# A change to a kernel

A Trainium2 kernel in raw Bass. Each change is traced through the code before it is run; then its result is given, and at the end why.

## The inputs

The reference program's inputs, by name, type and shape:

~~~text
L0_attn_hidden_states: float32 [4, 1024, 256]
L0_attn_in_proj_w: float32 [4, 1024, 256]
L0_attn_conv_w: float32 [4, 512, 4]
L0_attn_conv_b: float32 [4, 512]
L0_attn_x_proj_w: float32 [4, 48, 512]
L0_attn_dt_proj_w: float32 [4, 512, 16]
L0_attn_dt_proj_b: float32 [4, 512]
L0_attn_A_log: float32 [4, 512, 16]
L0_attn_D_param: float32 [4, 512]
L0_attn_out_proj_w: float32 [4, 256, 512]
L0_attn_norm_w: float32 [4, 256]
L0_attn_norm_f_w: float32 [256]
L0_ffn_w1_w: float32 [1024, 256]
L0_ffn_w1_s: float32 [1024]
L0_ffn_w2_w: float32 [1024, 256]
L0_ffn_w2_s: float32 [1024]
L0_ffn_h1_w: float32 [1024, 1024]
L0_ffn_h1_s: float32 [1024]
L0_ffn_h2_w: float32 [1024, 1024]
L0_ffn_h2_s: float32 [1024]
L0_ffn_w3_w: float32 [256, 1024]
L0_ffn_w3_s: float32 [256]
~~~

## The kernel

This version passes the check below. Parts that the changes do not touch are left out, as marked.

~~~python
from contextlib import ExitStack
import concourse.bass as bass
from concourse import mybir
ALU = mybir.AluOpType
ACT = mybir.ActivationFunctionType
F32 = mybir.dt.float32
P = 128
BATCH, LENGTH, DIM = 4, 1024, 256
LAYERS, STATES, TAPS = 4, 16, 4
INNER = 2 * DIM
RANK = DIM // 16
HIDDEN = 1024
EPS = 1e-5
TOK = 512
NT = TOK // P
DC = DIM // P
EC = INNER // P
HC = HIDDEN // P
HALVES = LENGTH // TOK
GROUP = 4
NG = STATES // GROUP
STEPS = NG * EC
XD = RANK + 2 * STATES
PAIR = 2
ROUNDS = BATCH * LAYERS
PER_PAIR = PAIR * LAYERS
SLOTS = ROUNDS + (BATCH // PAIR) * PAIR
V_NORM = 0
V_CONV = V_NORM + DC
V_CBIAS = V_CONV + EC * TAPS
V_DTBIAS = V_CBIAS + EC
V_SKIP = V_DTBIAS + EC
V_ALL = V_SKIP + EC
def past(count):
    return not isinstance(count, int) or count > 0
def slot_of(rnd):
    return rnd + PAIR * (rnd // PER_PAIR)
def layer_of(rnd):
    return (rnd % PER_PAIR) // PAIR
def rows(slot, half):
    return bass.ds(slot * LENGTH + half * TOK, TOK)
def tokens_view(dram_rows):
    return dram_rows.rearrange("(t p) d -> p t d", p=P)
# ... lines 44 to 48 left out
def normalise_input(nc, x, residual):
    units = BATCH * HALVES
    with ExitStack() as ctx:
        def sb(name, shape):
            return ctx.enter_context(nc.sbuf_tensor(name, shape, F32))
        def sem(name):
            return ctx.enter_context(nc.semaphore(name))
# ... lines 56 to 59 left out
        var = [sb(f"pre_var{h}", [P, NT]) for h in range(2)]
        root = [sb(f"pre_root{h}", [P, NT]) for h in range(2)]
        rstd = [sb(f"pre_rstd{h}", [P, NT]) for h in range(2)]
        loaded = [sem(f"pre_loaded{h}") for h in range(2)]
# ... lines 64 to 66 left out
        var_done = sem("pre_var_done")
        root_done = sem("pre_root_done")
        rstd_done = sem("pre_rstd_done")
        y_done = sem("pre_y_done")
        block = ctx.enter_context(nc.Block())
        @block.sync
        def _(sp):
            for u in range(units):
                h = u % 2
                if u >= 2:
                    sp.wait_ge(y_done, NT * (u - 1))
                sp.dma_start(xin[h][:], tokens_view(x[bass.ds(u * TOK, TOK), :])).then_inc(loaded[h], 16)
        @block.gpsimd
        def _(pool):
            for u in range(units):
                h = u % 2
                seq, half = u // HALVES, u % HALVES
                slot = slot_of(PER_PAIR * (seq // PAIR) + seq % PAIR)
                pool.wait_ge(y_done, NT * (u + 1))
                pool.dma_start(tokens_view(residual[rows(slot, half), :]), yout[h][:]).then_inc(stored[h], 16)
            for h in range(2):
                pool.wait_ge(stored[h], 16 * (units // 2))
        @block.scalar
        def _(act):
            for u in range(units):
                h = u % 2
                act.wait_ge(var_done, u + 1)
                act.activation(root[h][:], var[h][:], ACT.Sqrt).then_inc(root_done, 1)
        @block.vector
        def _(dve):
            for u in range(units):
                h = u % 2
                dve.wait_ge(loaded[h], 16 * (u // 2 + 1))
                for t in range(NT):
                    dve.bn_stats(stats[h][:, t, :], xin[h][:, t, :]).then_inc(stats_done, 1)
# ... lines 102 to 105 left out
                if u >= 2:
                    dve.wait_ge(root_done, u - 1)
                dve.tensor_scalar(var[h][:], moments[h][:, :, 1], EPS, None, ALU.add).then_inc(var_done, 1)
                dve.wait_ge(root_done, u + 1)
                dve.reciprocal(rstd[h][:], root[h][:]).then_inc(rstd_done, 1)
                dve.wait_ge(rstd_done, u + 1)
                if u >= 2:
                    dve.wait_ge(stored[h], 16 * (u // 2))
                for t in range(NT):
                    dve.tensor_scalar(yout[h][:, t, :], xin[h][:, t, :], moments[h][:, t, 0:1],
                                      rstd[h][:, t:t + 1], ALU.subtract, ALU.mult).then_inc(y_done, 1)
def mamba_layers(nc, residual, w_in, w_x, w_dt, w_out, vectors, a_log):
    with ExitStack() as ctx:
        def sb(name, shape):
            return ctx.enter_context(nc.sbuf_tensor(name, shape, F32))
        def sem(name):
            return ctx.enter_context(nc.semaphore(name))
# ... lines 123 to 156 left out
        ysum = [ctx.enter_context(nc.psum_tensor(f"ysum{c}", [P, TOK], F32)) for c in range(EC)]
        pq = [ctx.enter_context(nc.psum_tensor(f"pq{i}", [P, TOK], F32)) for i in range(2)]
        pp = [ctx.enter_context(nc.psum_tensor(f"pp{i}", [P, TOK], F32)) for i in range(2)]
# ... lines 160 to 171 left out
        scan_done, hlast_saved, hc_made = sem("scan_done"), sem("hlast_saved"), sem("hc_made")
# ... lines 173 to 177 left out
        block = ctx.enter_context(nc.Block())
# ... lines 179 to 209 left out
            def store(j, h):
                w = 2 * j + h
                sp.wait_ge(r_made, 2 * (w + 1))
                sp.dma_start(tokens_view(residual[rows(slot_of(j) + PAIR, h), :]), r_c[:]).then_inc(r_stored, 16)
            def stage(j, h, first=False, last=False):
                u = 2 * j + h
                if not first:
                    load_rc(j + h - 1, 1 - h)
                if not last:
                    load_ra(j + h, 1 - h)
                if h == 1 and not last:
                    load_alog(j + 1)
                if not first:
                    store(j + h - 1, 1 - h)
                if h == 0:
                    if not first:
                        sp.wait_ge(out_full, 2 * u)
                    sp.dma_start(wout[:], w_out[layer_of(j)].rearrange("(c p) d -> p c d", p=P)).then_inc(wout_loaded, 16)
                    if not isinstance(j, int) or j + 1 < ROUNDS:
                        load_prep_weights(j + 1)
# ... lines 230 to 713 left out
        def _(pool):
            def normalise(j, h):
                v = 2 * j + h
                pool.wait_ge(sq_made, NT * (v + 1))
                if past(v):
                    pool.wait_ge(hn_made, v)
                pool.tensor_tensor(msq[:], sq[:], per_dim[:], ALU.mult).then_inc(rs_made, 1)
                pool.wait_ge(rs_made, 3 * v + 1)
                pool.tensor_tensor(msq[:], msq[:], eps[:], ALU.add).then_inc(rs_made, 1)
                pool.wait_ge(rs_made, 3 * v + 2)
                pool.tensor_tensor(rs[:], msq[:], neg_half[:], ALU.pow).then_inc(rs_made, 1)
                pool.wait_ge(rs_made, 3 * v + 3)
                pool.tensor_tensor(r_a[:], r_a[:], rs[:].rearrange("p (t a) -> p t a", a=1).to_broadcast([P, NT, DIM]),
                                   ALU.mult).then_inc(hn_made, 1)
# ... lines 728 to 737 left out
            def inject(u, h, k):
# ... lines 739 to 745 left out
                pool.tensor_tensor(hx[c][:], dtu[h][:, c:c + 1, :].to_broadcast([P, GROUP, TOK]), b_all[g % 2][:],
                                   ALU.mult).then_inc(inject_made, 1)
            def stage(j, h, first=False, last=False):
                u = 2 * j + h
                jv, hv = j + h, 1 - h
                for k in range(STEPS):
                    inject(u, h, k)
                    if not last:
                        if k == 2:
                            normalise(jv, hv)
                        if k == 3:
                            lead(jv, hv)
            make_identity(pool, ident, ident_made)
            for tile, value in ((neg_half, -0.5), (eps, EPS), (per_dim, 1.0 / DIM), (zeros, 0.0)):
                pool.memset(tile[:], value).then_inc(ident_made, 1)
            pool.wait_ge(ident_made, 6)
            normalise(0, 0)
# ... lines 763 to 770 left out
def feed_forward(nc, x, residual, norm_f, w1, w2, h1, h2, w3, scales, w3_scale, out):
    units = BATCH * HALVES
    LN_ATT, LN_IN, LN_OUT = range(3)
    GATE, UP, MID1, MID2 = range(4)
    with ExitStack() as ctx:
        def sb(name, shape):
            return ctx.enter_context(nc.sbuf_tensor(name, shape, F32))
        def psum(name):
            return ctx.enter_context(nc.psum_tensor(name, [P, TOK], F32))
        def sem(name):
            return ctx.enter_context(nc.semaphore(name))
# ... lines 782 to 784 left out
        w1_sb = sb("w1_sb", [P, DC, HIDDEN])
        w2_sb = sb("w2_sb", [P, DC, HIDDEN])
        h1_sb = sb("h1_sb", [P, HC, HIDDEN])
        h2_sb = sb("h2_sb", [P, HC, HIDDEN])
        w3_sb = sb("w3_sb", [P, HC, DIM])
        sc_sb = sb("sc_sb", [P, 4, HC])
# ... lines 791 to 797 left out
        yT = sb("f_yT", [P, DC, TOK])
        ha = sb("f_ha", [P, HC, TOK])
        hb = sb("f_hb", [P, HC, TOK])
        hc = sb("f_hc", [P, HC, TOK])
# ... lines 802 to 807 left out
        var = [sb(f"f_var{i}", [P, NT]) for i in range(3)]
        rstd = [sb(f"f_rstd{i}", [P, NT]) for i in range(3)]
        pm = [psum(f"pm{i}") for i in range(4)]
        pt = [psum(f"pt{i}") for i in range(2)]
        po = [psum(f"po{i}") for i in range(2)]
        made = sem("f_made")
        w12_loaded, h1_loaded, h2_loaded, w3_loaded = (sem(f"f_{n}_loaded") for n in ("w12", "h1", "h2", "w3"))
        small_loaded = sem("f_small_loaded")
# ... lines 816 to 823 left out
        yT_full, yT_made = sem("f_yT_full"), sem("f_yT_made")
        gate_full, up_full, mid1_full, mid2_full = (sem(f"f_{n}_full") for n in ("gate", "up", "mid1", "mid2"))
        silu_made, ha_made, hb_made, hc_made = (sem(f"f_{n}_made") for n in ("silu", "ha", "hb", "hc"))
        o_full, o_scaled, o_normed, o_made = (sem(f"f_{n}") for n in ("o_full", "o_scaled", "o_normed", "o_made"))
        block = ctx.enter_context(nc.Block())
        def res_rows(u):
# ... lines 830 to 833 left out
        def _(sp):
            def load(u):
                if past(u):
                    sp.wait_ge(x1_made, u)
                sp.dma_start(r_in[:], tokens_view(residual[res_rows(u), :])).then_inc(r_loaded, 16)
                sp.dma_start(x_in[:], tokens_view(x[bass.ds(u * TOK, TOK), :])).then_inc(x_loaded, 16)
            def store(u):
                sp.wait_ge(o_made, u + 1)
                sp.dma_start(tokens_view(out[bass.ds(u * TOK, TOK), :]), o_sb[:]).then_inc(out_stored, 16)
            load(0)
            sp.dma_start(w1_sb[:], w1.rearrange("(c p) o -> p c o", p=P)).then_inc(w12_loaded, 16)
            sp.dma_start(w2_sb[:], w2.rearrange("(c p) o -> p c o", p=P)).then_inc(w12_loaded, 16)
            sp.dma_start(h1_sb[:], h1.rearrange("(c p) o -> p c o", p=P)).then_inc(h1_loaded, 16)
            sp.dma_start(h2_sb[:], h2.rearrange("(c p) o -> p c o", p=P)).then_inc(h2_loaded, 16)
            sp.dma_start(w3_sb[:], w3.rearrange("(c p) o -> p c o", p=P)).then_inc(w3_loaded, 16)
# ... lines 849 to 853 left out
            store(units - 1)
            sp.wait_ge(out_stored, 16 * units)
        @block.tensor
        def _(pe):
            def transposes(u):
                pe.wait_ge(y_made, NT * (u + 1))
                if past(u):
                    pe.wait_ge(yT_made, DC * u)
                for c in range(DC):
                    for t in range(NT):
                        i = pe.transpose(pt[c][:, t * P:(t + 1) * P], y[:, t, c * P:(c + 1) * P], ident[:])
                    i.then_inc(yT_full, 1)
            def gated_layers(u):
                pe.wait_ge(yT_made, DC * (u + 1))
                pe.wait_ge(w12_loaded, 32)
                for o in range(HC):
                    gate, up = pm[2 * o % 4], pm[(2 * o + 1) % 4]
                    if o >= 2:
                        pe.wait_ge(ha_made, HC * u + o - 2 + 1)
                    elif past(u):
                        pe.wait_ge(hc_made, HC * u)
                    for w_sb, tile, full in ((w1_sb, gate, gate_full), (w2_sb, up, up_full)):
                        for k in range(DC):
                            i = pe.matmul(tile[:], w_sb[:, k, o * P:(o + 1) * P], yT[:, k, :],
                                          start=(k == 0), stop=(k == DC - 1))
                        i.then_inc(full, 1)
            def middle_layer(u, w_sb, loaded, src, src_made, out_taken, full):
                pe.wait_ge(src_made, HC * (u + 1))
                pe.wait_ge(loaded, 16)
                for o in range(HC):
                    if o >= 4:
                        pe.wait_ge(out_taken, HC * u + o - 4 + 1)
                    for k in range(HC):
                        i = pe.matmul(pm[o % 4][:], w_sb[:, k, o * P:(o + 1) * P], src[:, k, :],
                                      start=(k == 0), stop=(k == HC - 1))
                    i.then_inc(full, 1)
            def last_layer(u):
                pe.wait_ge(hc_made, HC * (u + 1))
                pe.wait_ge(w3_loaded, 16)
                if past(u):
                    pe.wait_ge(o_scaled, 2 * u)
                for half in range(2):
                    for t in range(2):
                        tok = (2 * half + t) * P
                        for k in range(HC):
                            i = pe.matmul(po[half][:, t * DIM:(t + 1) * DIM], hc[:, k, tok:tok + P], w3_sb[:, k, :],
                                          start=(k == 0), stop=(k == HC - 1))
                    i.then_inc(o_full, 1)
            def unit(u, last=False):
                gated_layers(u)
                middle_layer(u, h1_sb, h1_loaded, ha, ha_made, hb_made, mid1_full)
                if not last:
                    transposes(u + 1)
                middle_layer(u, h2_sb, h2_loaded, hb, hb_made, hc_made, mid2_full)
                last_layer(u)
            pe.wait_ge(made, 2)
            transposes(0)
            with pe.Fori(0, units - 1) as u:
                unit(u)
            unit(units - 1, last=True)
        @block.scalar
        def _(act):
            def squares(u):
                act.wait_ge(r_loaded, 16 * (u + 1))
                if past(u):
                    act.wait_ge(yT_full, DC * u)
                    act.wait_ge(msq_made, 2 * u)
                for t in range(NT):
                    act.activation(y[:, t, :], r_in[:, t, :], ACT.Square,
                                   accum_out=sq[:, t:t + 1]).then_inc(sq_made, 1)
            def take_yT(u):
                if past(u):
                    act.wait_ge(up_full, HC * u)
                for c in range(DC):
                    act.wait_ge(yT_full, DC * u + c + 1)
                    act.activation(yT[:, c, :], pt[c][:], ACT.Copy).then_inc(yT_made, 1)
            def unit(u, last=False):
                if past(u):
                    act.wait_ge(mid1_full, HC * u)
                for o in range(HC):
                    act.wait_ge(gate_full, HC * u + o + 1)
                    act.activation(ha[:, o, :], pm[2 * o % 4][:], ACT.Silu,
                                   scale=sc_sb[:, GATE, o:o + 1]).then_inc(silu_made, 1)
                if not last:
                    squares(u + 1)
                if past(u):
                    act.wait_ge(mid2_full, HC * u)
                for o in range(HC):
                    act.wait_ge(mid1_full, HC * u + o + 1)
                    act.activation(hb[:, o, :], pm[o % 4][:], ACT.Gelu,
                                   scale=sc_sb[:, MID1, o:o + 1]).then_inc(hb_made, 1)
                if not last:
                    take_yT(u + 1)
                if past(u):
                    act.wait_ge(o_full, 2 * u)
                for o in range(HC):
                    act.wait_ge(mid2_full, HC * u + o + 1)
                    act.activation(hc[:, o, :], pm[o % 4][:], ACT.Gelu,
                                   scale=sc_sb[:, MID2, o:o + 1]).then_inc(hc_made, 1)
            act.dma_start(nf_sb[:], norm_f.rearrange("(a d) -> a d", a=1).to_broadcast([P, DIM])).then_inc(small_loaded, 16)
            act.dma_start(s3_sb[:], w3_scale.rearrange("(a d) -> a d", a=1).to_broadcast([P, DIM])).then_inc(small_loaded, 16)
            act.dma_start(sc_sb[:], scales).then_inc(small_loaded, 16)
            squares(0)
            take_yT(0)
            act.wait_ge(small_loaded, 48)
            with act.Fori(0, units - 1) as u:
                unit(u)
            unit(units - 1, last=True)
        @block.vector
        def _(dve):
            def moments(u, which, src):
                for t in range(NT):
                    dve.bn_stats(stats[which][:, t, :], src[:, t, :]).then_inc(stats_made[which], 1)
                dve.wait_ge(stats_made[which], NT * (u + 1))
                dve.tensor_copy(spare[:], s3_sb[:, 0:1])
                for t in range(NT):
                    dve.bn_aggr(mom[which][:, t, :], stats[which][:, t, :]).then_inc(mom_made[which], 1)
                dve.wait_ge(mom_made[which], NT * (u + 1))
                dve.tensor_scalar(var[which][:], mom[which][:, :, 1], EPS, None, ALU.add).then_inc(var_made[which], 1)
            def normalise(u, which, src, dst, done):
                dve.wait_ge(rstd_made[which], u + 1)
                for t in range(NT):
                    dve.tensor_scalar(dst[:, t, :], src[:, t, :], mom[which][:, t, 0:1], rstd[which][:, t:t + 1],
                                      ALU.subtract, ALU.mult).then_inc(done, 1)
            def prepare(u):
                dve.wait_ge(rms_made, u + 1)
                for t in range(NT):
                    dve.scalar_tensor_tensor(out=r_in[:, t, :], in0=r_in[:, t, :], scalar=rms[:, t:t + 1],
                                             in1=nf_sb[:], op0=ALU.mult, op1=ALU.mult).then_inc(att_scaled, 1)
                dve.wait_ge(att_scaled, NT * (u + 1))
                moments(u, LN_ATT, r_in)
                normalise(u, LN_ATT, r_in, r_in, att_normed)
                dve.wait_ge(att_normed, NT * (u + 1))
                dve.wait_ge(x_loaded, 16 * (u + 1))
                dve.tensor_tensor(x1_next[:], x_in[:], r_in[:], ALU.add).then_inc(x1_made, 1)
                dve.wait_ge(x1_made, u + 1)
                moments(u, LN_IN, x1_next)
                normalise(u, LN_IN, x1_next, y, y_made)
            def gated(u):
                for o in range(HC):
                    dve.wait_ge(silu_made, HC * u + o + 1)
                    dve.wait_ge(up_full, HC * u + o + 1)
                    dve.scalar_tensor_tensor(out=ha[:, o, :], in0=pm[(2 * o + 1) % 4][:],
                                             scalar=sc_sb[:, UP, o:o + 1], in1=ha[:, o, :],
                                             op0=ALU.mult, op1=ALU.mult).then_inc(ha_made, 1)
            def close(u):
                if past(u):
                    dve.wait_ge(out_stored, 16 * u)
                for half in range(2):
                    dve.wait_ge(o_full, 2 * u + half + 1)
                    dve.tensor_tensor(o_sb[:, 2 * half:2 * half + 2, :],
                                      po[half][:].rearrange("p (t d) -> p t d", d=DIM),
                                      s3_sb[:].rearrange("p (a d) -> p a d", a=1).to_broadcast([P, 2, DIM]),
                                      ALU.mult).then_inc(o_scaled, 1)
                dve.wait_ge(o_scaled, 2 * (u + 1))
                moments(u, LN_OUT, o_sb)
                normalise(u, LN_OUT, o_sb, o_sb, o_normed)
                dve.wait_ge(o_normed, NT * (u + 1))
                dve.tensor_tensor(o_sb[:], o_sb[:], x1[:], ALU.add).then_inc(o_made, 1)
            def move_x1(u):
                if past(u):
                    dve.wait_ge(o_made, u)
                dve.tensor_copy(x1[:], x1_next[:]).then_inc(x1_moved, 1)
                dve.wait_ge(x1_moved, u + 1)
            def unit(u, first=False, last=False):
                gated(u)
                if not first:
                    close(u - 1)
                move_x1(u)
                if not last:
                    prepare(u + 1)
            dve.wait_ge(small_loaded, 48)
            prepare(0)
            unit(0, first=True)
            with dve.Fori(1, units - 1) as u:
                unit(u)
            unit(units - 1, last=True)
            close(units - 1)
        @block.gpsimd
        def _(pool):
            def root(u, which):
                pool.wait_ge(var_made[which], u + 1)
                pool.tensor_tensor(rstd[which][:], var[which][:], neg_half[:], ALU.pow).then_inc(rstd_made[which], 1)
            def root_mean_square(u):
                pool.wait_ge(sq_made, NT * (u + 1))
                if past(u):
                    pool.wait_ge(rms_made, u)
                    pool.wait_ge(att_scaled, NT * u)
                pool.tensor_tensor(msq[:], sq[:], per_dim[:], ALU.mult).then_inc(msq_made, 1)
                pool.wait_ge(msq_made, 2 * u + 1)
                pool.tensor_tensor(msq[:], msq[:], eps[:], ALU.add).then_inc(msq_made, 1)
                pool.wait_ge(msq_made, 2 * u + 2)
                pool.tensor_tensor(rms[:], msq[:], neg_half[:], ALU.pow).then_inc(rms_made, 1)
            def unit(u, first=False, last=False):
                if not first:
                    root(u - 1, LN_OUT)
                if not last:
                    root_mean_square(u + 1)
                    root(u + 1, LN_ATT)
                    root(u + 1, LN_IN)
            make_identity(pool, ident, made)
            for tile, value in ((neg_half, -0.5), (eps, EPS), (per_dim, 1.0 / DIM)):
                pool.memset(tile[:], value).then_inc(made, 1)
            pool.wait_ge(made, 5)
            root_mean_square(0)
# ... lines 1059 to 1065 left out
def build(nc, x, w_in, w_x, w_dt, w_out, vectors, a_log, norm_f, w1, w2, h1, h2, w3, scales, w3_scale, out):
    residual = nc.dram_tensor("residual", [SLOTS * LENGTH, DIM], F32).ap()
    normalise_input(nc, x, residual)
    mamba_layers(nc, residual, w_in, w_x, w_dt, w_out, vectors, a_log)
    feed_forward(nc, x, residual, norm_f, w1, w2, h1, h2, w3, scales, w3_scale, out)
# ... lines 1071 to 1073 left out
def kernel(**inputs):
# ... lines 1075 to 1094 left out
    aps = {k: nc.dram_tensor(f"{k}_dram", v.shape, F32, kind="ExternalInput").ap() for k, v in arrays.items()}
    out = nc.dram_tensor("out_dram", (BATCH * LENGTH, DIM), F32, kind="ExternalOutput").ap()
# ... lines 1097 to 1100 left out
~~~

## The check

Each version is built for the chip and then run in the instruction-level simulator with its race detector on. The run must end, and the outputs must be finite and agree with the reference within bounds. A version can fail by a data race, a semaphore race, a deadlock, NaN or inf, wrong values, a read of memory that it has not written, or a refusal by the build. The simulator fills memory that was never written with NaN and refuses most reads of bytes that still belong to an earlier tile. The race detector takes semaphore waits and drains, with what follows from them, as order. Queue order serves between TensorE's matmuls and transposes, except in the row-tile case below; on another engine it does not order a compute instruction's write after an earlier compute instruction's read, whatever the distance. It also counts as data races, when nothing orders them, two engines on one PSUM bank and 32-partition quadrant, reads included; two matmuls from different row tiles of one tiling mode into one bank and quadrant; and two Pool instructions in which different Q7 cores both read or both write the same 16 partitions, the cores being counted from each operand's start partition. A wait on an engine's compute instruction covers its earlier compute instructions. Most reads of SBUF or PSUM bytes last written under another tensor's name are refused, padding included.

## Change 1, to the kernel above

~~~diff
--- before.py
+++ after.py
@@ -4,6 +4,8 @@
 ALU = mybir.AluOpType
 ACT = mybir.ActivationFunctionType
 F32 = mybir.dt.float32
+F32R = mybir.dt.float32r
+I32 = mybir.dt.int32
 P = 128
 BATCH, LENGTH, DIM = 4, 1024, 256
 LAYERS, STATES, TAPS = 4, 16, 4
@@ -46,8 +48,15 @@
     pool.wait_ge(made, 1)
     pool.affine_select(out=ident[:], in_=ident[:], compare_op=ALU.not_equal, fill=1.0, base=0,
                        pattern=[[-1, P]], channel_multiplier=1).then_inc(made, 1)
-def normalise_input(nc, x, residual):
+def normalise_input(nc, x, residual, weights, exact):
     units = BATCH * HALVES
+    cols = DC * HIDDEN
+    chunks = []
+    for w in weights:
+        rows_of_chunk = cols * P // w.shape[1]
+        chunks += [w[r:r + rows_of_chunk, :].rearrange("(c p) o -> p c o", p=P)
+                   for r in range(0, w.shape[0], rows_of_chunk)]
+    RING = 3
     with ExitStack() as ctx:
         def sb(name, shape):
             return ctx.enter_context(nc.sbuf_tensor(name, shape, F32))
@@ -60,6 +69,13 @@
         var = [sb(f"pre_var{h}", [P, NT]) for h in range(2)]
         root = [sb(f"pre_root{h}", [P, NT]) for h in range(2)]
         rstd = [sb(f"pre_rstd{h}", [P, NT]) for h in range(2)]
+        wt = [sb(f"pre_wt{i}", [P, cols]) for i in range(RING)]
+        rounded = [ctx.enter_context(nc.sbuf_tensor(f"pre_rounded{i}", [P, cols], F32R)) for i in range(2)]
+        lost = sb("pre_lost", [P, len(chunks)])
+        lost_sum = sb("pre_lost_sum", [P, 1])
+        ones = sb("pre_ones", [P, 1])
+        exact_sb = ctx.enter_context(nc.sbuf_tensor("pre_exact", [1, 1], I32))
+        lost_all = ctx.enter_context(nc.psum_tensor("pre_lost_all", [P, TOK], F32))
         loaded = [sem(f"pre_loaded{h}") for h in range(2)]
         stored = [sem(f"pre_stored{h}") for h in range(2)]
         stats_done = sem("pre_stats_done")
@@ -68,6 +84,10 @@
         root_done = sem("pre_root_done")
         rstd_done = sem("pre_rstd_done")
         y_done = sem("pre_y_done")
+        wt_loaded = [sem(f"pre_wt_loaded{i}") for i in range(RING)]
+        rounded_made, diff_made, lost_made = sem("pre_rounded_made"), sem("pre_diff_made"), sem("pre_lost_made")
+        ones_made, lost_all_made = sem("pre_ones_made"), sem("pre_lost_all_made")
+        exact_made, exact_stored = sem("pre_exact_made"), sem("pre_exact_stored")
         block = ctx.enter_context(nc.Block())
         @block.sync
         def _(sp):
@@ -76,10 +96,25 @@
                 if u >= 2:
                     sp.wait_ge(y_done, NT * (u - 1))
                 sp.dma_start(xin[h][:], tokens_view(x[bass.ds(u * TOK, TOK), :])).then_inc(loaded[h], 16)
+            sp.wait_ge(exact_made, 1)
+            sp.dma_start(exact, exact_sb[:]).then_inc(exact_stored, 16)
+            sp.wait_ge(exact_stored, 16)
+        @block.tensor
+        def _(pe):
+            pe.wait_ge(ones_made, 1)
+            pe.wait_ge(lost_made, len(chunks) + 1)
+            pe.matmul(lost_all[0:1, 0:1], lost_sum[:], ones[:], start=True, stop=True).then_inc(lost_all_made, 1)
         @block.gpsimd
         def _(pool):
+            def differ(i):
+                pool.wait_ge(rounded_made, i + 1)
+                pool.tensor_tensor(wt[i % RING][:], wt[i % RING][:], rounded[i % 2][:],
+                                   ALU.subtract).then_inc(diff_made, 1)
+            for i in range(len(chunks) - units):
+                differ(i)
             for u in range(units):
                 h = u % 2
+                differ(len(chunks) - units + u)
                 seq, half = u // HALVES, u % HALVES
                 slot = slot_of(PER_PAIR * (seq // PAIR) + seq % PAIR)
                 pool.wait_ge(y_done, NT * (u + 1))
@@ -88,12 +123,36 @@
                 pool.wait_ge(stored[h], 16 * (units // 2))
         @block.scalar
         def _(act):
-            for u in range(units):
-                h = u % 2
-                act.wait_ge(var_done, u + 1)
-                act.activation(root[h][:], var[h][:], ACT.Sqrt).then_inc(root_done, 1)
+            def load_chunk(i):
+                if i >= RING:
+                    act.wait_ge(lost_made, i - RING + 1)
+                act.dma_start(wt[i % RING][:].rearrange("p (c o) -> p c o", o=chunks[i].shape[2]),
+                              chunks[i]).then_inc(wt_loaded[i % RING], 16)
+            def add_up(i):
+                act.wait_ge(diff_made, i + 1)
+                act.activation(wt[i % RING][:], wt[i % RING][:], ACT.Abs,
+                               accum_out=lost[:, i:i + 1]).then_inc(lost_made, 1)
+            for i in range(RING):
+                load_chunk(i)
+            for i in range(len(chunks)):
+                if i < units:
+                    h = i % 2
+                    act.wait_ge(var_done, i + 1)
+                    act.activation(root[h][:], var[h][:], ACT.Sqrt).then_inc(root_done, 1)
+                act.wait_ge(wt_loaded[i % RING], 16 * (i // RING + 1))
+                if i >= 2:
+                    act.wait_ge(diff_made, i - 1)
+                act.activation(rounded[i % 2][:], wt[i % RING][:], ACT.Copy).then_inc(rounded_made, 1)
+                if i >= 1:
+                    add_up(i - 1)
+                    if i - 1 + RING < len(chunks):
+                        load_chunk(i - 1 + RING)
+            add_up(len(chunks) - 1)
+            act.wait_ge(lost_made, len(chunks))
+            act.activation(lost[:], lost[:], ACT.Copy, accum_out=lost_sum[:]).then_inc(lost_made, 1)
         @block.vector
         def _(dve):
+            dve.memset(ones[:], 1.0).then_inc(ones_made, 1)
             for u in range(units):
                 h = u % 2
                 dve.wait_ge(loaded[h], 16 * (u // 2 + 1))
@@ -114,6 +173,8 @@
                 for t in range(NT):
                     dve.tensor_scalar(yout[h][:, t, :], xin[h][:, t, :], moments[h][:, t, 0:1],
                                       rstd[h][:, t:t + 1], ALU.subtract, ALU.mult).then_inc(y_done, 1)
+            dve.wait_ge(lost_all_made, 1)
+            dve.tensor_scalar(exact_sb[:], lost_all[0:1, 0:1], 0.0, None, ALU.is_equal).then_inc(exact_made, 1)
 def mamba_layers(nc, residual, w_in, w_x, w_dt, w_out, vectors, a_log):
     with ExitStack() as ctx:
         def sb(name, shape):
@@ -768,7 +829,7 @@
                 stage(j, 1)
             stage(ROUNDS - 1, 0)
             stage(ROUNDS - 1, 1, last=True)
-def feed_forward(nc, x, residual, norm_f, w1, w2, h1, h2, w3, scales, w3_scale, out):
+def feed_forward(nc, x, residual, exact, norm_f, w1, w2, h1, h2, w3, scales, w3_scale, out):
     units = BATCH * HALVES
     LN_ATT, LN_IN, LN_OUT = range(3)
     GATE, UP, MID1, MID2 = range(4)
@@ -782,11 +843,6 @@
         ident = sb("f_ident", [P, P])
         neg_half, eps, per_dim = sb("f_neg_half", [P, NT]), sb("f_eps", [P, NT]), sb("f_per_dim", [P, NT])
         spare = sb("f_spare", [P, 1])
-        w1_sb = sb("w1_sb", [P, DC, HIDDEN])
-        w2_sb = sb("w2_sb", [P, DC, HIDDEN])
-        h1_sb = sb("h1_sb", [P, HC, HIDDEN])
-        h2_sb = sb("h2_sb", [P, HC, HIDDEN])
-        w3_sb = sb("w3_sb", [P, HC, DIM])
         sc_sb = sb("sc_sb", [P, 4, HC])
         s3_sb = sb("s3_sb", [P, DIM])
         nf_sb = sb("nf_sb", [P, DIM])
@@ -795,10 +851,17 @@
         x1_next = sb("f_x1_next", [P, NT, DIM])
         x1 = sb("f_x1", [P, NT, DIM])
         y = sb("f_y", [P, NT, DIM])
-        yT = sb("f_yT", [P, DC, TOK])
-        ha = sb("f_ha", [P, HC, TOK])
-        hb = sb("f_hb", [P, HC, TOK])
-        hc = sb("f_hc", [P, HC, TOK])
+        raw = [sb(f"f_raw{i}", [P, TOK]) for i in range(4)]
+        def operands(split):
+            n, dtype, kind = (2, F32R, "split") if split else (1, F32, "whole")
+            with ExitStack() as place:
+                def tile(name, shape):
+                    return place.enter_context(nc.sbuf_tensor(f"f_{name}_{kind}", shape, dtype))
+                weights = (tile("w1", [P, DC, HIDDEN]), tile("w2", [P, DC, HIDDEN]), tile("h1", [P, HC, HIDDEN]),
+                           tile("h2", [P, HC, HIDDEN]), tile("w3", [P, HC, DIM]))
+                yT, ha, hb = tile("yT", [P, n, DC, TOK]), tile("ha", [P, n, HC, TOK]), tile("hb", [P, n, HC, TOK])
+            return weights, yT, (ha, hb, ha)
+        exact_sb = ctx.enter_context(nc.sbuf_tensor("f_exact_sb", [1, 1], I32))
         o_sb = sb("f_o", [P, NT, DIM])
         sq = sb("f_sq", [P, NT])
         msq = sb("f_msq", [P, NT])
@@ -807,6 +870,7 @@
         mom = [sb(f"f_mom{i}", [P, NT, 2]) for i in range(3)]
         var = [sb(f"f_var{i}", [P, NT]) for i in range(3)]
         rstd = [sb(f"f_rstd{i}", [P, NT]) for i in range(3)]
+        by_program = {split: operands(split) for split in (True, False)}
         pm = [psum(f"pm{i}") for i in range(4)]
         pt = [psum(f"pt{i}") for i in range(2)]
         po = [psum(f"po{i}") for i in range(2)]
@@ -822,10 +886,26 @@
         att_scaled, att_normed, x1_made, y_made = (sem(f"f_{n}") for n in ("att_scaled", "att_normed", "x1_made", "y_made"))
         x1_moved = sem("f_x1_moved")
         yT_full, yT_made = sem("f_yT_full"), sem("f_yT_made")
+        exact_loaded, yT_low_made = sem("f_exact_loaded"), sem("f_yT_low_made")
         gate_full, up_full, mid1_full, mid2_full = (sem(f"f_{n}_full") for n in ("gate", "up", "mid1", "mid2"))
-        silu_made, ha_made, hb_made, hc_made = (sem(f"f_{n}_made") for n in ("silu", "ha", "hb", "hc"))
+        silu_made = sem("f_silu_made")
+        chunk_made = [sem(f"f_chunk_made{i}") for i in range(3)]
+        high_made = [sem(f"f_high_made{i}") for i in range(3)]
+        low_made = [sem(f"f_low_made{i}") for i in range(3)]
         o_full, o_scaled, o_normed, o_made = (sem(f"f_{n}") for n in ("o_full", "o_scaled", "o_normed", "o_made"))
         block = ctx.enter_context(nc.Block())
+        def parts(split):
+            return range(2 if split else 1)
+        def chunk(layer, o, split):
+            hidden = by_program[split][2]
+            return raw[o % 4][:] if split else hidden[layer][:, 0, o, :]
+        def choose(engine, program):
+            engine.wait_ge(exact_loaded, 16)
+            flag = engine.value_load(exact_sb[0:1, 0:1])
+            with engine.If(flag == 1):
+                program(True)
+            with engine.Else():
+                program(False)
         def res_rows(u):
             seq = u // HALVES
             pair = seq // PAIR
@@ -840,12 +920,8 @@
             def store(u):
                 sp.wait_ge(o_made, u + 1)
                 sp.dma_start(tokens_view(out[bass.ds(u * TOK, TOK), :]), o_sb[:]).then_inc(out_stored, 16)
+            sp.dma_start(exact_sb[:], exact).then_inc(exact_loaded, 16)
             load(0)
-            sp.dma_start(w1_sb[:], w1.rearrange("(c p) o -> p c o", p=P)).then_inc(w12_loaded, 16)
-            sp.dma_start(w2_sb[:], w2.rearrange("(c p) o -> p c o", p=P)).then_inc(w12_loaded, 16)
-            sp.dma_start(h1_sb[:], h1.rearrange("(c p) o -> p c o", p=P)).then_inc(h1_loaded, 16)
-            sp.dma_start(h2_sb[:], h2.rearrange("(c p) o -> p c o", p=P)).then_inc(h2_loaded, 16)
-            sp.dma_start(w3_sb[:], w3.rearrange("(c p) o -> p c o", p=P)).then_inc(w3_loaded, 16)
             load(1)
             with sp.Fori(0, units - 2) as u:
                 load(u + 2)
@@ -855,40 +931,60 @@
             sp.wait_ge(out_stored, 16 * units)
         @block.tensor
         def _(pe):
-            def transposes(u):
+            def transposes(u, split):
                 pe.wait_ge(y_made, NT * (u + 1))
                 if past(u):
                     pe.wait_ge(yT_made, DC * u)
+                    if split:
+                        pe.wait_ge(yT_low_made, DC * u)
                 for c in range(DC):
                     for t in range(NT):
                         i = pe.transpose(pt[c][:, t * P:(t + 1) * P], y[:, t, c * P:(c + 1) * P], ident[:])
                     i.then_inc(yT_full, 1)
-            def gated_layers(u):
+            def await_chunk(u, layer, k, split):
+                if split:
+                    pe.wait_ge(high_made[layer], HC * u + k + 1)
+                    pe.wait_ge(low_made[layer], HC * u + k + 1)
+                else:
+                    pe.wait_ge(chunk_made[layer], HC * u + k + 1)
+            def gated_layers(u, split):
+                (w1_sb, w2_sb, *_), yT, _ = by_program[split]
                 pe.wait_ge(yT_made, DC * (u + 1))
+                if split:
+                    pe.wait_ge(yT_low_made, DC * (u + 1))
                 pe.wait_ge(w12_loaded, 32)
                 for o in range(HC):
                     gate, up = pm[2 * o % 4], pm[(2 * o + 1) % 4]
                     if o >= 2:
-                        pe.wait_ge(ha_made, HC * u + o - 2 + 1)
+                        pe.wait_ge(chunk_made[0], HC * u + o - 2 + 1)
                     elif past(u):
-                        pe.wait_ge(hc_made, HC * u)
+                        pe.wait_ge(chunk_made[2], HC * u)
                     for w_sb, tile, full in ((w1_sb, gate, gate_full), (w2_sb, up, up_full)):
                         for k in range(DC):
-                            i = pe.matmul(tile[:], w_sb[:, k, o * P:(o + 1) * P], yT[:, k, :],
-                                          start=(k == 0), stop=(k == DC - 1))
+                            for part in parts(split):
+                                i = pe.matmul(tile[:], w_sb[:, k, o * P:(o + 1) * P],
+                                              yT[:, part, k, :], start=(k == 0 and part == 0),
+                                              stop=(k == DC - 1 and part == parts(split)[-1]))
                         i.then_inc(full, 1)
-            def middle_layer(u, w_sb, loaded, src, src_made, out_taken, full):
-                pe.wait_ge(src_made, HC * (u + 1))
+            def middle_layer(u, w_sb, loaded, layer, full, split):
+                hidden = by_program[split][2]
+                before = layer - 1
                 pe.wait_ge(loaded, 16)
+                pe.wait_ge(chunk_made[before], HC * u + (7 if before == 0 else 5))
                 for o in range(HC):
                     if o >= 4:
-                        pe.wait_ge(out_taken, HC * u + o - 4 + 1)
+                        pe.wait_ge(chunk_made[layer], HC * u + o - 4 + 1)
                     for k in range(HC):
-                        i = pe.matmul(pm[o % 4][:], w_sb[:, k, o * P:(o + 1) * P], src[:, k, :],
-                                      start=(k == 0), stop=(k == HC - 1))
+                        if o == 0:
+                            await_chunk(u, before, k, split)
+                        for part in parts(split):
+                            i = pe.matmul(pm[o % 4][:], w_sb[:, k, o * P:(o + 1) * P],
+                                          hidden[before][:, part, k, :],
+                                          start=(k == 0 and part == 0),
+                                          stop=(k == HC - 1 and part == parts(split)[-1]))
                     i.then_inc(full, 1)
-            def last_layer(u):
-                pe.wait_ge(hc_made, HC * (u + 1))
+            def last_layer(u, split):
+                (*_, w3_sb), _, hidden = by_program[split]
                 pe.wait_ge(w3_loaded, 16)
                 if past(u):
                     pe.wait_ge(o_scaled, 2 * u)
@@ -896,21 +992,29 @@
                     for t in range(2):
                         tok = (2 * half + t) * P
                         for k in range(HC):
-                            i = pe.matmul(po[half][:, t * DIM:(t + 1) * DIM], hc[:, k, tok:tok + P], w3_sb[:, k, :],
-                                          start=(k == 0), stop=(k == HC - 1))
+                            if half == 0 and t == 0:
+                                await_chunk(u, 2, k, split)
+                            for part in parts(split):
+                                i = pe.matmul(po[half][:, t * DIM:(t + 1) * DIM],
+                                              hidden[2][:, part, k, tok:tok + P],
+                                              w3_sb[:, k, :], start=(k == 0 and part == 0),
+                                              stop=(k == HC - 1 and part == parts(split)[-1]))
                     i.then_inc(o_full, 1)
-            def unit(u, last=False):
-                gated_layers(u)
-                middle_layer(u, h1_sb, h1_loaded, ha, ha_made, hb_made, mid1_full)
-                if not last:
-                    transposes(u + 1)
-                middle_layer(u, h2_sb, h2_loaded, hb, hb_made, hc_made, mid2_full)
-                last_layer(u)
+            def program(split):
+                h1_sb, h2_sb = by_program[split][0][2:4]
+                def unit(u, last=False):
+                    gated_layers(u, split)
+                    middle_layer(u, h1_sb, h1_loaded, 1, mid1_full, split)
+                    middle_layer(u, h2_sb, h2_loaded, 2, mid2_full, split)
+                    if not last:
+                        transposes(u + 1, split)
+                    last_layer(u, split)
+                transposes(0, split)
+                with pe.Fori(0, units - 1) as u:
+                    unit(u)
+                unit(units - 1, last=True)
             pe.wait_ge(made, 2)
-            transposes(0)
-            with pe.Fori(0, units - 1) as u:
-                unit(u)
-            unit(units - 1, last=True)
+            choose(pe, program)
         @block.scalar
         def _(act):
             def squares(u):
@@ -921,44 +1025,64 @@
                 for t in range(NT):
                     act.activation(y[:, t, :], r_in[:, t, :], ACT.Square,
                                    accum_out=sq[:, t:t + 1]).then_inc(sq_made, 1)
-            def take_yT(u):
+            def take_yT(u, split):
+                yT = by_program[split][1]
                 if past(u):
                     act.wait_ge(up_full, HC * u)
                 for c in range(DC):
                     act.wait_ge(yT_full, DC * u + c + 1)
-                    act.activation(yT[:, c, :], pt[c][:], ACT.Copy).then_inc(yT_made, 1)
-            def unit(u, last=False):
-                if past(u):
-                    act.wait_ge(mid1_full, HC * u)
+                    act.activation(yT[:, 0, c, :], pt[c][:], ACT.Copy).then_inc(yT_made, 1)
+            def await_raw(u, layer, o):
+                if o >= 4:
+                    act.wait_ge(low_made[layer], HC * u + o - 4 + 1)
+                elif layer > 0:
+                    act.wait_ge(low_made[layer - 1], HC * u + o + 4 + 1)
+                elif past(u):
+                    act.wait_ge(low_made[2], HC * (u - 1) + o + 4 + 1)
+            def high(u, layer, o):
+                hidden = by_program[True][2]
+                act.wait_ge(chunk_made[layer], HC * u + o + 1)
+                act.activation(hidden[layer][:, 0, o, :], raw[o % 4][:],
+                               ACT.Copy).then_inc(high_made[layer], 1)
+            def layer_outputs(u, layer, split):
+                full = (gate_full, mid1_full, mid2_full)[layer]
+                func = ACT.Silu if layer == 0 else ACT.Gelu
+                scales = (GATE, MID1, MID2)[layer]
                 for o in range(HC):
-                    act.wait_ge(gate_full, HC * u + o + 1)
-                    act.activation(ha[:, o, :], pm[2 * o % 4][:], ACT.Silu,
-                                   scale=sc_sb[:, GATE, o:o + 1]).then_inc(silu_made, 1)
-                if not last:
-                    squares(u + 1)
-                if past(u):
-                    act.wait_ge(mid2_full, HC * u)
-                for o in range(HC):
-                    act.wait_ge(mid1_full, HC * u + o + 1)
-                    act.activation(hb[:, o, :], pm[o % 4][:], ACT.Gelu,
-                                   scale=sc_sb[:, MID1, o:o + 1]).then_inc(hb_made, 1)
-                if not last:
-                    take_yT(u + 1)
-                if past(u):
-                    act.wait_ge(o_full, 2 * u)
-                for o in range(HC):
-                    act.wait_ge(mid2_full, HC * u + o + 1)
-                    act.activation(hc[:, o, :], pm[o % 4][:], ACT.Gelu,
-                                   scale=sc_sb[:, MID2, o:o + 1]).then_inc(hc_made, 1)
+                    if split:
+                        await_raw(u, layer, o)
+                    act.wait_ge(full, HC * u + o + 1)
+                    tile = pm[2 * o % 4] if layer == 0 else pm[o % 4]
+                    act.activation(chunk(layer, o, split), tile[:], func, scale=sc_sb[:, scales, o:o + 1]).then_inc(
+                        silu_made if layer == 0 else chunk_made[layer], 1)
+                    if split and o >= 1:
+                        high(u, layer, o - 1)
+                if split:
+                    high(u, layer, HC - 1)
+            def program(split):
+                def unit(u, last=False):
+                    if past(u):
+                        act.wait_ge(o_full, 2 * u)
+                    layer_outputs(u, 0, split)
+                    if not last:
+                        squares(u + 1)
+                    if past(u):
+                        act.wait_ge(mid2_full, HC * u)
+                    layer_outputs(u, 1, split)
+                    act.wait_ge(mid1_full, HC * (u + 1))
+                    layer_outputs(u, 2, split)
+                    if not last:
+                        take_yT(u + 1, split)
+                take_yT(0, split)
+                act.wait_ge(small_loaded, 48)
+                with act.Fori(0, units - 1) as u:
+                    unit(u)
+                unit(units - 1, last=True)
             act.dma_start(nf_sb[:], norm_f.rearrange("(a d) -> a d", a=1).to_broadcast([P, DIM])).then_inc(small_loaded, 16)
             act.dma_start(s3_sb[:], w3_scale.rearrange("(a d) -> a d", a=1).to_broadcast([P, DIM])).then_inc(small_loaded, 16)
             act.dma_start(sc_sb[:], scales).then_inc(small_loaded, 16)
             squares(0)
-            take_yT(0)
-            act.wait_ge(small_loaded, 48)
-            with act.Fori(0, units - 1) as u:
-                unit(u)
-            unit(units - 1, last=True)
+            choose(act, program)
         @block.vector
         def _(dve):
             def moments(u, which, src):
@@ -975,28 +1099,45 @@
                 for t in range(NT):
                     dve.tensor_scalar(dst[:, t, :], src[:, t, :], mom[which][:, t, 0:1], rstd[which][:, t:t + 1],
                                       ALU.subtract, ALU.mult).then_inc(done, 1)
-            def prepare(u):
+            def scale_att(u):
                 dve.wait_ge(rms_made, u + 1)
                 for t in range(NT):
                     dve.scalar_tensor_tensor(out=r_in[:, t, :], in0=r_in[:, t, :], scalar=rms[:, t:t + 1],
                                              in1=nf_sb[:], op0=ALU.mult, op1=ALU.mult).then_inc(att_scaled, 1)
                 dve.wait_ge(att_scaled, NT * (u + 1))
                 moments(u, LN_ATT, r_in)
+            def make_x1(u):
                 normalise(u, LN_ATT, r_in, r_in, att_normed)
                 dve.wait_ge(att_normed, NT * (u + 1))
                 dve.wait_ge(x_loaded, 16 * (u + 1))
                 dve.tensor_tensor(x1_next[:], x_in[:], r_in[:], ALU.add).then_inc(x1_made, 1)
                 dve.wait_ge(x1_made, u + 1)
                 moments(u, LN_IN, x1_next)
+            def make_y(u):
                 normalise(u, LN_IN, x1_next, y, y_made)
-            def gated(u):
+            def yT_low(u):
+                yT = by_program[True][1]
+                for c in range(DC):
+                    dve.wait_ge(yT_made, DC * u + c + 1)
+                    dve.tensor_tensor(yT[:, 1, c, :], pt[c][:], yT[:, 0, c, :],
+                                      ALU.subtract).then_inc(yT_low_made, 1)
+            def low(u, layer, o):
+                hidden = by_program[True][2]
+                dve.wait_ge(high_made[layer], HC * u + o + 1)
+                dve.tensor_tensor(hidden[layer][:, 1, o, :], raw[o % 4][:],
+                                  hidden[layer][:, 0, o, :], ALU.subtract).then_inc(low_made[layer], 1)
+            def gated(u, split):
                 for o in range(HC):
                     dve.wait_ge(silu_made, HC * u + o + 1)
                     dve.wait_ge(up_full, HC * u + o + 1)
-                    dve.scalar_tensor_tensor(out=ha[:, o, :], in0=pm[(2 * o + 1) % 4][:],
-                                             scalar=sc_sb[:, UP, o:o + 1], in1=ha[:, o, :],
-                                             op0=ALU.mult, op1=ALU.mult).then_inc(ha_made, 1)
-            def close(u):
+                    tile = chunk(0, o, split)
+                    dve.scalar_tensor_tensor(out=tile, in0=pm[(2 * o + 1) % 4][:], scalar=sc_sb[:, UP, o:o + 1],
+                                             in1=tile, op0=ALU.mult, op1=ALU.mult).then_inc(chunk_made[0], 1)
+                    if split and o >= 1:
+                        low(u, 0, o - 1)
+                if split:
+                    low(u, 0, HC - 1)
+            def scale_out(u):
                 if past(u):
                     dve.wait_ge(out_stored, 16 * u)
                 for half in range(2):
@@ -1007,6 +1148,7 @@
                                       ALU.mult).then_inc(o_scaled, 1)
                 dve.wait_ge(o_scaled, 2 * (u + 1))
                 moments(u, LN_OUT, o_sb)
+            def add_out(u):
                 normalise(u, LN_OUT, o_sb, o_sb, o_normed)
                 dve.wait_ge(o_normed, NT * (u + 1))
                 dve.tensor_tensor(o_sb[:], o_sb[:], x1[:], ALU.add).then_inc(o_made, 1)
@@ -1015,22 +1157,50 @@
                     dve.wait_ge(o_made, u)
                 dve.tensor_copy(x1[:], x1_next[:]).then_inc(x1_moved, 1)
                 dve.wait_ge(x1_moved, u + 1)
-            def unit(u, first=False, last=False):
-                gated(u)
-                if not first:
-                    close(u - 1)
-                move_x1(u)
-                if not last:
-                    prepare(u + 1)
+            def program(split):
+                def unit(u, first=False, last=False):
+                    gated(u, split)
+                    for o in range(HC):
+                        if o == 0 and not first:
+                            scale_out(u - 1)
+                        if o == 1:
+                            if not first:
+                                add_out(u - 1)
+                            move_x1(u)
+                        if not last:
+                            if o == 3:
+                                scale_att(u + 1)
+                            if o == 5:
+                                make_x1(u + 1)
+                            if o == 7:
+                                make_y(u + 1)
+                        if split:
+                            low(u, 1, o)
+                    if split:
+                        for o in range(HC):
+                            low(u, 2, o)
+                        if not last:
+                            yT_low(u + 1)
+                if split:
+                    yT_low(0)
+                unit(0, first=True)
+                with dve.Fori(1, units - 1) as u:
+                    unit(u)
+                unit(units - 1, last=True)
             dve.wait_ge(small_loaded, 48)
-            prepare(0)
-            unit(0, first=True)
-            with dve.Fori(1, units - 1) as u:
-                unit(u)
-            unit(units - 1, last=True)
-            close(units - 1)
+            scale_att(0)
+            make_x1(0)
+            make_y(0)
+            choose(dve, program)
+            scale_out(units - 1)
+            add_out(units - 1)
         @block.gpsimd
         def _(pool):
+            def load_weights(split):
+                loads = zip((w1, w2, h1, h2, w3), by_program[split][0],
+                            (w12_loaded, w12_loaded, h1_loaded, h2_loaded, w3_loaded))
+                for dram, tile, loaded in loads:
+                    pool.dma_start(tile[:], dram.rearrange("(c p) o -> p c o", p=P)).then_inc(loaded, 16)
             def root(u, which):
                 pool.wait_ge(var_made[which], u + 1)
                 pool.tensor_tensor(rstd[which][:], var[which][:], neg_half[:], ALU.pow).then_inc(rstd_made[which], 1)
@@ -1054,6 +1224,7 @@
             make_identity(pool, ident, made)
             for tile, value in ((neg_half, -0.5), (eps, EPS), (per_dim, 1.0 / DIM)):
                 pool.memset(tile[:], value).then_inc(made, 1)
+            choose(pool, load_weights)
             pool.wait_ge(made, 5)
             root_mean_square(0)
             root(0, LN_ATT)
@@ -1065,9 +1236,10 @@
             root(units - 1, LN_OUT)
 def build(nc, x, w_in, w_x, w_dt, w_out, vectors, a_log, norm_f, w1, w2, h1, h2, w3, scales, w3_scale, out):
     residual = nc.dram_tensor("residual", [SLOTS * LENGTH, DIM], F32).ap()
-    normalise_input(nc, x, residual)
+    exact = nc.dram_tensor("exact", [1, 1], I32).ap()
+    normalise_input(nc, x, residual, (w1, w2, h1, h2, w3), exact)
     mamba_layers(nc, residual, w_in, w_x, w_dt, w_out, vectors, a_log)
-    feed_forward(nc, x, residual, norm_f, w1, w2, h1, h2, w3, scales, w3_scale, out)
+    feed_forward(nc, x, residual, exact, norm_f, w1, w2, h1, h2, w3, scales, w3_scale, out)
 def by_partition(np, a):
     layers, channels = a.shape[:2]
     return a.reshape(layers, channels // P, P, -1).transpose(0, 2, 1, 3).reshape(layers, P, -1)
~~~

### Trace

1. The diff, hunk by hunk.
- Adds dtype names `F32R` and `I32`.
- `normalise_input` takes `weights` and `exact`; it builds `chunks` and sets `RING = 3`.
- New SBUF: `wt` x3, `rounded` x2 (F32R), `lost`, `lost_sum`, `ones`, `exact_sb`. New PSUM: `lost_all`.
- New semaphores: `wt_loaded` x3, `rounded_made`, `diff_made`, `lost_made`, `ones_made`, `lost_all_made`, `exact_made`, `exact_stored`.
- SP stores `exact`; PE gets one matmul.
- Pool gets `differ`: three calls up front, then one at the top of each unit.
- ACT merges the eight Sqrt with the chunk loop and issues the chunk DMAs.
- DVE gets a memset and a final `is_equal`.
- `feed_forward`: weight tiles move into `operands(split)`, two overlaid sets; adds `raw` x4, `exact_sb`, `chunk_made`, `high_made`, `low_made`, `yT_low_made`, `choose`.
- PE, ACT and DVE programs are parameterised by `split`; Pool loads the weights; DVE phases are interleaved with `low`.
- `build` passes `exact`.

2. Shapes of the chunks. `cols = DC * HIDDEN` = 2048. By `feed_forward`'s rearranges, `w1` and `w2` are [256, 1024], `h1` and `h2` are [1024, 1024], and `w3` is [1024, 256]. For width 1024, `rows_of_chunk` = 2048*128/1024 = 256, giving 1, 1, 4 and 4 chunks. For `w3` it is 1024, giving 1 chunk. The total is 11, and `units` = 8. Each chunk view holds 2048 elements per partition (2x1024 or 8x256), which matches `wt`.

3. Is the `wt` ring reused safely? `load_chunk(3)` waits `lost_made >= 1`, which is `add_up(0)`. That waited `diff_made >= 1`, which waited `rounded_made >= 1`, which follows the DMA wait. All users of slot 0 are therefore finished. Each slot has its own `wt_loaded`, waited at `16 * (i // RING + 1)`. `rounded[i % 2]` at i = 2 waits `diff_made >= 1`, so `differ(0)` has finished reading. No race appears here.

4. Does the merged ordering of Pool, ACT and DVE make progress? The queues involved are Pool: `differ(0)`, `differ(1)`, `differ(2)`, then for u = 0 `differ(len(chunks) - units + u)` = `differ(3)`, then `pool.wait_ge(y_done, 4)` and the store of unit 0, which increments `stored[0]`.
`differ(3)` waits `rounded_made >= 4`, the Copy of ACT's trip i = 3.

5. ACT by hand.
- Trip 0: waits `var_done >= 1`, Sqrt 0, Copy 0 (`rounded_made` 1).
- Trip 1: `var_done >= 2`, Sqrt 1, Copy 1 (2), `add_up(0)` after `diff_made >= 1`, load 3.
- Trip 2: `var_done >= 3`, Sqrt 2, `diff_made >= 1`, Copy 2 (3), `add_up(1)`, load 4.
- Trip 3: since `i < units`, it first runs `act.wait_ge(var_done, i + 1)`, that is 4. Copy 3 stands behind that wait.

6. DVE by hand.
- Unit 0: `var_done` 1, `root_done >= 1`, reciprocal, `y_done` 4; no `stored` wait.
- Unit 1: `var_done` 2, `root_done >= 2`, `y_done` 8; no `stored` wait.
- Unit 2: `root_done >= 1`, `var_done` 3, `root_done >= 3` met by ACT's trip 2. Then `if u >= 2: dve.wait_ge(stored[h], 16 * (u // 2))` demands `stored[0] >= 16`, the completed store of unit 0.
- Unit 3's `var` write, the fourth increment of `var_done`, is behind that wait.

7. The question is whether something else can raise one of these counts. `stored[0]` rises only by Pool's store of an even unit; the first is behind `differ(3)`. `rounded_made` rises only by ACT's Copy; the fourth is behind `var_done >= 4`. `var_done` rises only in DVE's unit loop; the fourth is behind `stored[0] >= 16`. The cycle is Pool `rounded_made >= 4`, ACT `var_done >= 4`, DVE `stored[0] >= 16`, Pool again. The Trainium skill describes the ScalarE, VectorE and GpSimd queues as strict FIFO, so no later instruction overtakes these waits. Final state: `rounded_made` 3, `diff_made` 3, `var_done` 3, `root_done` 3, `stored[0]` 0. The left-out lines 102 to 105 sit before `var`'s write on DVE and cannot remove the printed waits. In the version before the change Pool's store waited only on `y_done`, and ACT's Sqrt only on `var_done`, so this cycle is new.

8. Could a shift in the chunk count open it? With 11 chunks the offset is 3, so store u is behind Copy u + 3, which is behind `var` of unit u + 3, which is behind y of unit u + 2, which needs store u. The offset would have to be smaller for it to clear; the shapes fix it.

9. Could the build refuse first? Space in `feed_forward`: the split set takes 88 KiB of weights, 8 KiB of `yT` and 64 KiB of `ha` and `hb`, so 160 KiB. `raw` adds 8, the six [P, 4, 256] tiles 24, and the scales and identity about 2.6, giving near 195 KiB, under about 208. The whole set is smaller and overlays the split one, and no SBUF tile is allocated after it in the printed lines. PSUM stays at 8 banks there, and one in `normalise_input`.

10. Operand legality. Loading F32 DRAM into F32R tiles is a casting DMA, which the Trainium skill ties to GpSimd; `load_weights` issues from `pool`. ACT's chunk DMAs are F32 to F32. Split matmuls take F32R on both sides, written as F32R by ACT, DVE and the DMA. Pool's `differ` touches SBUF only. `lost_all[0:1, 0:1]` is written by PE and read by DVE after `lost_all_made`. Nothing printed here is refused.

11. Remaining places, briefly. `exact` is written to DRAM and SP waits `exact_stored` before the block ends. `choose` waits `exact_loaded >= 16` on each engine. In the split path `high` waits `chunk_made`, `low` waits `high_made`, and `await_raw` guards the four `raw` slots by `low_made`. None of this is reached, since the first block stops.

12. Weighing. The three-engine cycle in `normalise_input` is certain on every schedule and comes within the first units of the first block. No earlier race was found among the printed accesses, and no refusal. The forecast is a deadlock: DVE in unit 2 at `stored[0]`, ACT in trip 3 at `var_done`, Pool in `differ(3)` at `rounded_made`.

Verdict before the run: it deadlocks (chance of passing: 3 in 100).

### Result

The version deadlocked.

~~~text
DeadlockException: Deadlock detected!
simulate(): machine quiescent with 23 timeline(s) still parked — deadlock:
  core 0 I-143: parked on SemWait { wait: SyncWait { sync_type: semaphore, id: 106, ant_name: Some("pre_var_done"), wait_mode: sem_ge_imm, wait_value: Some(4), wait_reg: None }, receive_overhead_ns: 8 }
  core 0 I-275: parked on SemWait { wait: SyncWait { sync_type: semaphore, id: 102, ant_name: Some("pre_stored0"), wait_mode: sem_ge_imm, wait_value: Some(16), wait_reg: None }, receive_overhead_ns: 7 }
  core 0 I-59: parked on SemWait { wait: SyncWait { sync_type: semaphore, id: 109, ant_name: Some("pre_y_done"), wait_mode: sem_ge_imm, wait_value: Some(12), wait_reg: None }, receive_overhead_ns: 0 }
[cut]
~~~

## Trying a fix

Step 7 found it: `pre_var_done` 4 (I-143) is ACT's trip 3, `pre_stored0` 16 (I-275) is DVE's unit 2, and `pre_y_done` 12 (I-59) is SP's load of unit 4 behind them. Pool's wait is cut. Store `u` must precede `differ(len(chunks) - units + u)`.

~~~diff
--- before.py
+++ after.py
@@ -115,9 +115,9 @@
             for u in range(units):
                 h = u % 2
-                differ(len(chunks) - units + u)
                 seq, half = u // HALVES, u % HALVES
                 slot = slot_of(PER_PAIR * (seq // PAIR) + seq % PAIR)
                 pool.wait_ge(y_done, NT * (u + 1))
                 pool.dma_start(tokens_view(residual[rows(slot, half), :]), yout[h][:]).then_inc(stored[h], 16)
+                differ(len(chunks) - units + u)
             for h in range(2):
                 pool.wait_ge(stored[h], 16 * (units // 2))
~~~

Store `u` now stands behind `differ(u + 2)`, hence Copy `u + 2` and `var` of unit `u + 2`, which needs store `u - 1`, already issued. The cycle is open, and all 11 chunks are still processed. Tiles and counts stay the same. What remains is `feed_forward`, not yet reached: its printed waits close no cycle, but `low_made[2]` is awaited at a negative count in the loop's trip 0, which may misbehave. Chance of passing: 77 in 100.

The patched version stopped with an error in the simulator.

~~~text
ValueError: sem-ge-reg wait on semaphore #217 (f_low_made2) compares with register Activation_tmp_10523 = -3, which the hardware reads as unsigned 4294967293. A wait value must be between 0 and 2147483647.
~~~

### A second try, on top of the first

The run shows the first fault gone: the deadlock in `normalise_input` has given way to one it hid, in `feed_forward`. `f_low_made2` is `low_made[2]`, and the one printed wait on it by ACT that goes below zero is in `await_raw`, added by the change: `HC * (u - 1) + o + 4 + 1`. ACT's loop starts at 0 with a symbolic `u`, for which `past(u)` returns true. At `u` = 0, layer 0, `o` = 0 the value is 8 * (-1) + 5 = -3, read as 4294967293; `o` = 1 and 2 give -2 and -1. One repair is a count that is 0 in trip 0 and in later trips covers `low` of the previous unit: `HC * u` does. The other printed loop waits stay at or above zero.

~~~diff
--- before.py
+++ after.py
@@ -1039,5 +1039,5 @@
                     act.wait_ge(low_made[layer - 1], HC * u + o + 4 + 1)
                 elif past(u):
-                    act.wait_ge(low_made[2], HC * (u - 1) + o + 4 + 1)
+                    act.wait_ge(low_made[2], HC * u)
             def high(u, layer, o):
                 hidden = by_program[True][2]
~~~

`HC * u` is 0 in trip 0 and afterwards asks for all eight `low` calls of layer 2 in unit `u - 1`. That adds no dependency: ACT's unit already waits `o_full` at `2 * u`, and PE's `last_layer` awaited those same increments through `await_chunk`. Every `raw` slot is therefore free, and no cycle arises. The remaining risk is a race or value error further into the split program, or likely in left-out lines, which this stop may still hide. Chance of passing: 83 in 100.

The patched version passed the check.

The run confirms both patches: the pipeline ends and the check passes, though not on a chip. They cure both faults. The second adds no order, since `o_full` already covered those `low` calls; the first makes `differ(u + 3)` wait for unit `u`'s `y_done`. "must precede" is too strong: running ACT's Sqrt after the Copy in each trip would also open the cycle.

## Why change 1 failed

The deciding rule for the deadlock is the one step 7 cites, that the ScalarE, VectorE and GpSimd queues are strict FIFO (the Trainium skill, "PSUM — Partial Sum Buffer"). A cycle of waits at the heads of such queues never clears. Before the change neither Pool's store nor ACT's Sqrt stood behind chunk work. By the code a chip would hang too: no other increment can satisfy these waits.

The second fault has its own rule, given by the second run: a wait value taken from a register is read as unsigned, so it must not go below zero in any trip of a loop. `past(u)` does not protect a symbolic `u`, since it returns true for trip 0 as well. Before the change `await_raw` did not exist, and ACT's printed loop waits in `feed_forward` began at zero or above.

The trace in hindsight. Steps 4 to 7 decided the first result, and the counts they derived agree with the message. Step 8 holds: at an offset of 2, store `u` would need only store `u - 1`, and that is the offset the patched version has in effect. Step 7 met left-out lines 102 to 105 but rested on printed waits, and step 9's sum used tiles partly left out. Step 11 was too quick: it passed `await_raw` as a guard without putting the loop's first trip into its count. The deadlock hid that, and the run after the first patch showed it.

To carry over. When new work is interleaved into several engines' existing in-order programs, follow each wait to its increment across all the queues for the first few units, and check that a buffer-freeing store is not queued behind work that needs a unit waiting for that store. Then put the first trip of every loop into each wait's count: it must not be negative, and code behind a deadlock still has to be checked.
